# A change to a kernel

A Trainium2 kernel in raw Bass. Each change is traced through the code before it is run; then its result is given, and at the end why.

## The inputs

The reference program's inputs, by name, type and shape:

~~~text
x: float32 [4, 1024, 256]
ctx_768: float32 [4, 77, 192]
L0_attn_w_attn: float32 [768, 256]
L0_attn_w_proj: float32 [256, 256]
L0_xattn_Wq: float32 [256, 1024]
L0_xattn_Wk: float32 [192, 1024]
L0_xattn_Wv: float32 [192, 1024]
L0_xattn_Wo: float32 [1024, 256]
L0_xattn_bo: float32 [256]
L0_ffn_w_gate: float32 [1024, 256]
L0_ffn_w_up: float32 [1024, 256]
L0_ffn_w_down: float32 [256, 1024]
L1_attn_W: float32 [784, 256]
L1_xattn_Wq: float32 [256, 512]
L1_xattn_Wk: float32 [192, 512]
L1_xattn_Wv: float32 [192, 512]
L1_xattn_Wo: float32 [512, 256]
L1_xattn_bo: float32 [256]
L1_ffn_w_gate: float32 [704, 256]
L1_ffn_w_up: float32 [704, 256]
L1_ffn_w_down: float32 [256, 704]
~~~

## The kernel

This version passes the check below. Parts that the changes do not touch are left out, as marked.

~~~python
from contextlib import ExitStack
import numpy as np
import concourse.bass as bass
from concourse import mybir
F32 = mybir.dt.float32
BF16 = mybir.dt.bfloat16
I32 = mybir.dt.int32
ALU = mybir.AluOpType
ACT = mybir.ActivationFunctionType
AX = mybir.AxisListType
P = 128
BATCH, T, C = 4, 1024, 256
NT = T // P
CC = C // P
H, D = 16, 16
HALF = 512
TPB = HALF // P
HG = 4
NG = H // HG
VW = 32
M, DC, DH = 77, 192, 64
KC = DC // 2
XHEADS = (16, 8)
FF0, FF1, BLK = 1024, 704, 16
EPS_LN = 1e-5
EPS_POW = 1e-7
NEG = -1e30
ROUND = 1.5 * 2.0 ** 23
ROUND_FP4 = 1.5 * 2.0 ** 22
RSQRT_BITS = float(0x5F3759DF)
BELOW = 1.0 - 2.0 ** -24
PARTS_Q = (0, 0, 0, 1, 1, 2)
PARTS_K = (0, 1, 2, 0, 1, 0)
NP6 = len(PARTS_Q)
ALIBI_ROWS = 6
MAX_ROW = ALIBI_ROWS + NP6 * D
L0_ROWS = MAX_ROW + 3
L1_ROWS = NP6 * D
def truncated_parts(v, n):
    rest, out = np.asarray(v, np.float64), []
    for _ in range(n):
        hi = (rest.astype(np.float32).view(np.uint32) & np.uint32(0xFFFF0000)).view(np.float32)
        out.append((hi.view(np.uint32) >> np.uint32(16)).astype(np.uint16))
        rest = rest - hi
    return out
# ... lines 46 to 49 left out
    one = np.full((H, T), 0x3F80, np.uint16)
# ... lines 51 to 61 left out
class Engines:
    def __init__(self, nc, ctx):
        self.engine = {"tensor": nc.tensor, "vector": nc.vector, "scalar": nc.scalar, "gpsimd": nc.gpsimd,
                       "sync": nc.sync}
        self.done = {e: ctx.enter_context(nc.semaphore(f"{e}_done")) for e in self.engine if e != "sync"}
        self.value = {}
        self.waited = {e: {} for e in self.engine}
    def wait(self, engine, *waits):
        for w in waits:
            if w is None:
                continue
            sem, value = w
            if self.waited[engine].get(id(sem), 0) >= value:
                continue
            self.waited[engine][id(sem)] = value
            self.engine[engine].wait_ge(sem, value)
    def emit(self, engine, instruction, *waits, signal=True):
        self.wait(engine, *waits)
        issued = instruction(self.engine[engine])
        if not signal:
            return None
        sem = self.done[engine]
        self.value[id(sem)] = self.value.get(id(sem), 0) + 1
        issued.then_inc(sem, 1)
        return sem, self.value[id(sem)]
    def dma(self, dst, src, sem, *waits, engine="sync"):
        self.wait(engine, *waits)
        self.value[id(sem)] = self.value.get(id(sem), 0) + 16
        self.engine[engine].dma_start(dst, src).then_inc(sem, 16)
        return sem, self.value[id(sem)]
class Ring:
    def __init__(self, buffers):
        self.buffers, self.free = buffers, [None] * len(buffers)
        self.idle = list(range(len(buffers)))
    def take(self):
        at = self.idle.pop(0)
        return self.buffers[at], self.free[at], at
    def release(self, at, last_reader):
        self.free[at] = last_reader
        self.idle.append(at)
def merged(*streams):
    live = [[g, total / pace, 0.0] for g, total, pace in streams]
    while live:
        s = min(live, key=lambda x: x[2] / x[1])
        try:
            cost = next(s[0])
            s[2] += cost
            yield cost
        except StopIteration:
            live.remove(s)
def staggered(tiles, lag):
    tiles, live = list(tiles), []
    while tiles or live:
        if tiles and (not live or (len(live) == 1 and live[0][1] >= lag)):
            live.append([tiles.pop(0), 0])
        for one in list(live):
            try:
                cost = next(one[0])
                one[1] += 1
                yield cost
            except StopIteration:
                live.remove(one)
def build(nc, x, ctxt, w, consts, out):
    ctx = ExitStack()
    with ctx:
        eng = Engines(nc, ctx)
        emit, dma = eng.emit, eng.dma
        def sb(name, shape, dt=F32):
            return ctx.enter_context(nc.sbuf_tensor(name, shape, dt))
        def sem(name):
            return ctx.enter_context(nc.semaphore(name))
        def scratch(name, shape, dt):
            return nc.dram_tensor(name, shape, dt, kind="Internal").ap()
        banks = [ctx.enter_context(nc.psum_tensor(f"bank{i}", [P, HALF], F32)) for i in range(8)]
# ... lines 136 to 138 left out
        X = sb("X", [P, BATCH, NT, C])
# ... lines 140 to 144 left out
        SQ = [sb(f"SQ{i}", [P, HG, T], BF16) for i in range(2)]
        SK = [sb(f"SK{i}", [P, HG, T], BF16) for i in range(2)]
        V = sb("V", [P, NT, H, VW])
# ... lines 148 to 150 left out
        NPR = 8
# ... lines 152 to 157 left out
        Y = sb("Y", [P, NT, C])
# ... lines 159 to 168 left out
        G = sb("G", [H, T])
# ... lines 170 to 173 left out
        NPAIR = NT * (NT - 1) // 2
# ... lines 175 to 185 left out
        ARENA = 9344
        arena = sb("arena", [P, ARENA])
        class Arena:
            def __init__(self):
                self.at = 0
# ... lines 191 to 203 left out
        LOADS_B = "gpsimd"
# ... lines 205 to 249 left out
        def layer_norm_stats(b, s):
            m = ln_mem[s]
            for t in range(NT):
                st = emit("vector", lambda e, t=t: e.bn_stats(m["stats"][:, t, :], X[:, b, t, :]),
                          x_written[b], m["last"])
            for t in range(NT):
                ag = emit("vector", lambda e, t=t: e.bn_aggr(m["mv"][:, t, :], m["stats"][:, t, :]), st)
            var = m["mv"][:, :, 1:2].rearrange("p t o -> p (t o)")
            ve = emit("vector", lambda e: e.tensor_scalar(m["v"][:, :], var, EPS_LN, None, ALU.add), ag)
            yi, vi = m["y"][:, :].bitcast(I32), m["v"][:, :].bitcast(I32)
            y = emit("vector", lambda e: e.tensor_scalar(yi, vi, 1, None, ALU.logical_shift_right), ve)
            y = emit("vector", lambda e: e.tensor_scalar(yi, yi, -1.0, RSQRT_BITS, ALU.mult, ALU.add), y)
            for _ in range(4):
                a = emit("vector", lambda e: e.tensor_tensor(m["t"][:, :], m["y"][:, :], m["y"][:, :], ALU.mult), y)
                a = emit("vector", lambda e: e.scalar_tensor_tensor(
                    m["t"][:, :], m["t"][:, :], -0.5, m["v"][:, :], ALU.mult, ALU.mult), a)
                y = emit("vector", lambda e: e.scalar_tensor_tensor(
                    m["y"][:, :], m["t"][:, :], 1.5, m["y"][:, :], ALU.add, ALU.mult), a)
            return y
        def normed(b, s, t, n, dst, stats, *waits):
            m = ln_mem[s]
            for i in range(n):
                done = emit("vector", lambda e, i=i: e.tensor_scalar(
                    dst[:, i, :], X[:, b, t + i, :], m["mv"][:, t + i, 0:1], m["y"][:, t + i:t + i + 1],
                    ALU.subtract, ALU.mult), stats, *waits)
            m["last"] = done
            return done
        def normed_transposed(b, s, dst, dst_free):
            stats = layer_norm_stats(b, s)
            yield 0
# ... lines 280 to 475 left out
        def exponentials(b, g):
            i = g % 2
            for half in range(2):
                q_end = (half + 1) * HALF
                out_bank = out_banks[half]
                waiting = []
                def weigh(kt, q0, width, ready, probs, last):
                    for h in range(HG):
                        mm = emit("tensor", lambda e, h=h: e.matmul(
                            out_bank[h * VW:(h + 1) * VW, HALF - width:HALF], V[:, kt, g * HG + h, :],
                            probs[h][0][:, 0:width], start=kt == 0, stop=last),
                            ready[h], v_ready[0], out_bank_free[half])
                        prob.release(probs[h][1], mm)
                    return mm
                keys = (half + 1) * TPB
                for kt in range(keys):
# ... lines 492 to 495 left out
                    for h in range(HG):
# ... lines 497 to 510 left out
                        probs.append((pr, pi))
                        if h == HG // 2 - 1 and waiting:
                            weigh(*waiting.pop(), False)
                        yield 0.85 * width
                    waiting.append((kt, q0, width, ready, probs))
                last = weigh(*waiting.pop(), True)
                yield from normalised(0, b, g, half, last)
            slot_free[i] = last
            V_free[0] = last
        def normalised(l, b, g, half, last):
            ot, ot_free, oi = outT.take()
            cp = emit("scalar", lambda e: e.activation(ot[:, :], out_banks[half][:, :], ACT.Copy), last, ot_free)
# ... lines 523 to 566 left out
        def powers(b, g):
            i = g % 2
            for half in range(2):
# ... lines 570 to 600 left out
                for h in range(HG):
                    decay[h] = diagonal_decays(h)
                    yield 300
                def weigh(kt, q0, width, ready, probs, diag):
                    c0 = HALF - width
                    for h in range(HG):
# ... lines 607 to 626 left out
                squaring = []
                def square(pr, pi, width, ab, kt, diag, h, ready):
                    sq = emit("scalar", lambda e: e.activation(
                        pr[:, 0:width], pr[:, 0:width], ACT.Square, bias=EPS_POW / 2, scale=0.5), ab)
                    dg = None
                    if diag:
                        n = kt - tiles[0]
                        dg = emit("gpsimd", lambda e: e.tensor_tensor(
                            pr[:, 0:P], pr[:, 0:P], decays[h][:, n * P:(n + 1) * P], ALU.mult), sq, decay[h])
                        decays_free[h] = dg
                    ready.append((sq, dg))
                for kt in range((half + 1) * TPB):
                    q0 = max(half * HALF, kt * P)
                    width = q_end - q0
                    diag = kt in tiles
                    ready, probs = [], []
                    for h in range(HG):
                        bank, free, at = ring.take()
                        mm = emit("tensor", lambda e, h=h, bank=bank: e.matmul(
                            bank[:, 0:width], SK[i][0:L1_ROWS, h, kt * P:(kt + 1) * P],
                            SQ[i][0:L1_ROWS, h, q0:q_end], start=True, stop=True), free, *operands_here[g])
                        pr, pr_free, pi = prob.take()
                        if h % 2:
                            ab = emit("vector", lambda e, bank=bank, pr=pr: e.tensor_scalar(
                                pr[:, 0:width].bitcast(I32), bank[:, 0:width].bitcast(I32), 0x7FFFFFFF, None,
                                ALU.bitwise_and), mm, pr_free)
                        else:
                            ab = emit("scalar", lambda e, bank=bank, pr=pr: e.activation(
# ... lines 655 to 659 left out
                        probs.append((pr, pi))
                        if h == HG // 2 and waiting:
                            weigh(*waiting.pop())
                        yield 0.85 * width
                    waiting.append((kt, q0, width, ready, probs, diag))
                square(*squaring.pop())
                last = weigh(*waiting.pop())
                first = 1 if half == 0 else 0
                oc, oc_free, ci = outT.take()
# ... lines 669 to 733 left out
        def cross_attention_weights(l, tail=False):
# ... lines 735 to 738 left out
            VB = a([2, 2, BATCH * M])
# ... lines 740 to 747 left out
            def load_w(j):
                i, cols = j % 2, slice(j * P, (j + 1) * P)
                for dst, name in ((wk, "Wk"), (wv, "Wv")):
                    dma(dst[0:KC, i], w[pre + name][:, cols].rearrange("(c p) n -> p c n", p=KC), s_xw[i], w_free[i],
                        *free)
                dma(wq[:, i], w[pre + "Wq"][cols, :], s_xw[i])
                return dma(wo[:, i], w[pre + "Wo"][cols, :], s_xw[i])
# ... lines 755 to 829 left out
        def cross_attention(l, b):
# ... lines 831 to 836 left out
            A, VO = a([CC, rows]), a([nk, C])
# ... lines 838 to 850 left out
            prob_free, pT_free, xT_free = [None, None], [None], [None]
            written = []
            def tile(t):
                i = t % 2
                xn, xn_free, xi = ln_mem["b"]["xn"].take()
                nready = normed(b, "b", t, 1, xn, stats, xn_free)
                bias_on = emit("gpsimd", lambda e: e.tensor_tensor(
                    X[:, b, t, :], X[:, b, t, :], bias, ALU.add), nready, here)
                yield 50
                bank, bfree, at = ring.take()
                for c in range(CC):
                    tr = emit("tensor", lambda e, c=c: e.transpose(
                        bank[:, c * P:(c + 1) * P], xn[:, 0, c * P:(c + 1) * P], ident[:, :]), nready, bfree,
                        signal=c == CC - 1)
                ln_mem["b"]["xn"].release(xi, tr)
                cx = emit("scalar", lambda e: e.activation(
                    xT, bank[:, 0:C].rearrange("p (c q) -> p c q", c=CC), ACT.Copy), tr, xT_free[0], *free)
                ring.release(at, cx)
                yield 200
                for h0, n in groups:
                    bank, bfree, at = ring.take()
                    cols = slice(h0 * M, (h0 + n) * M)
                    for c in range(CC):
                        mm = emit("tensor", lambda e, c=c: e.matmul(
                            bank[:, 0:n * M], xT[:, c, :], A[:, c, cols], start=c == 0, stop=c == CC - 1),
                            cx, bfree, here, signal=c == CC - 1)
                    sc = bank[:, 0:n * M].rearrange("p (h m) -> p h m", h=n)
                    m1 = emit("vector", lambda e: e.tensor_reduce(
                        mx[:, i, h0:h0 + n], sc, op=ALU.max, axis=AX.X), mm, *free, prob_free[i])
# ... lines 880 to 884 left out
                    yield 1300
                xT_free[0] = mm
                ex = emit("scalar", lambda e: e.activation(prob_x[i], prob_x[i], ACT.Exp), sub)
                yield 100
                pv = prob_x[i].rearrange("p (h m) -> p h m", h=nh)
                su = emit("vector", lambda e: e.tensor_reduce(rs[:, i], pv, op=ALU.add, axis=AX.X), ex)
                rc = emit("vector", lambda e: e.reciprocal(rs[:, i], rs[:, i]), su)
                nm = emit("gpsimd", lambda e: e.tensor_tensor(
                    pv, pv, rs[:, i].unsqueeze(2).to_broadcast([P, nh, M]), ALU.mult), rc)
                yield 100
                yield 0
                for k0 in range(0, nk, TPB):
                    n = min(TPB, nk - k0)
                    bank, bfree, at = ring.take()
# ... lines 899 to 921 left out
                pT_free[0] = mm
                on = emit("vector", lambda e: e.tensor_tensor(
                    X[:, b, t, :], X[:, b, t, :], bank[:, 0:C], ALU.add), mm, bias_on)
                written.append(on)
                ring.release(at, on)
                yield 430 * nk
            yield from staggered((tile(t) for t in range(NT)), 6)
            x_written[b] = written[-1]
            arena_free[0] = (mm_last(), x_written[b])
        def mm_last():
            s = eng.done["tensor"]
            return s, eng.value[id(s)]
        def ternary_weights():
# ... lines 935 to 938 left out
            for n, (name, width) in enumerate((("w_gate", FF0), ("w_up", FF0), ("w_down", C))):
# ... lines 940 to 955 left out
                yield 500
            arena_free[0] = (last, tern_ready[0])
        tern_ready = [None]
        def bitlinear_ffn(b):
            a = Arena()
            free = arena_free[0] or ()
            xq_f, xq, xT = a([2, C]), a([2, C], BF16), a([2, CC, P], BF16)
            sig, hid = a([FF0]), a([2, FF0])
            gu_w, down_w = a([2, CC, FF0], BF16), a([FF0 // P, C], BF16)
            dma(gu_w, tern_dram[0:2].rearrange("a p (c n) -> p a c n", c=CC), s_phase_w, tern_ready[0], *free,
                engine=LOADS_B)
            here = dma(down_w, tern_dram[2].rearrange("p (k n) -> p k n", n=C), s_phase_w, engine=LOADS_B)
            hq, hT = a([2, FF0], BF16), a([2, FF0 // P, P], BF16)
            sc = a([2, 8])
            stats = layer_norm_stats(b, "b")
            xT_free, hid_free, hT_free, hq_free, xq_free = ([None, None] for _ in range(5))
            sc_free, sig_free, written = [None, None], [None], []
            def quantised(src, tmp, dst, si, *waits):
                am = emit("vector", lambda e: e.tensor_reduce(si[:, 0:1], src, op=ALU.max, axis=AX.X,
                                                              apply_absolute_value=True), *waits)
                am = emit("vector", lambda e: e.tensor_scalar(si[:, 0:1], si[:, 0:1], 1e-5, None, ALU.max), am)
                iv = emit("vector", lambda e: e.reciprocal(si[:, 1:2], si[:, 0:1]), am)
                iv = emit("vector", lambda e: e.tensor_scalar(si[:, 1:2], si[:, 1:2], 127.0, None, ALU.mult), iv)
                q = emit("vector", lambda e: e.tensor_scalar(tmp, src, si[:, 1:2], ROUND, ALU.mult, ALU.add), iv)
                return emit("vector", lambda e: e.tensor_scalar(dst, tmp, ROUND, 127.0, ALU.subtract, ALU.min), q)
            def tile(t):
                i = t % 2
                xn, xn_free, xi = ln_mem["b"]["xn"].take()
                nready = normed(b, "b", t, 1, xn, stats, xn_free)
                si = sc[:, i]
                q = quantised(xn[:, 0, :], xq_f[:, i], xq[:, i], si, nready, *free, xq_free[i], sc_free[i])
                ln_mem["b"]["xn"].release(xi, q)
                g2 = emit("vector", lambda e: e.tensor_scalar(
                    si[:, 2:3], si[:, 0:1], tern_scale[:, 0:1], 0.5 / 127.0, ALU.mult, ALU.mult), tern_ready[0], q)
                us = emit("vector", lambda e: e.tensor_scalar(
                    si[:, 3:4], si[:, 0:1], tern_scale[:, 1:2], 1.0 / 127.0, ALU.mult, ALU.mult))
                us = emit("vector", lambda e: e.tensor_tensor(si[:, 3:4], si[:, 3:4], si[:, 2:3], ALU.mult), us)
                yield 50
                bank, bfree, at = ring.take()
                bv = bank[:, 0:P].bitcast(BF16)
                for c in range(CC):
                    tr = emit("tensor", lambda e, c=c: e.transpose(
                        bv[:, c * P:(c + 1) * P], xq[:, i, c * P:(c + 1) * P], ident_bf[:, :]), q, bfree,
                        masks_ready, signal=c == CC - 1)
                xq_free[i] = tr
                cx = emit("scalar", lambda e: e.activation(
                    xT[:, i], bv.rearrange("p (c q) -> p c q", c=CC), ACT.Copy), tr, xT_free[i], *free)
                ring.release(at, cx)
                yield 200
                for half in range(2):
                    cols = slice(half * HALF, (half + 1) * HALF)
                    bank_g, gfree, g_at = ring.take()
                    for c in range(CC):
                        mm = emit("tensor", lambda e, c=c: e.matmul(
                            bank_g[:, :], xT[:, i, c, :], gu_w[:, 0, c, cols], start=c == 0, stop=c == CC - 1),
                            cx, gfree, here, signal=c == CC - 1)
                    th = emit("scalar", lambda e: e.activation(
                        sig[:, cols], bank_g[:, :], ACT.Tanh, scale=si[:, 2:3]), mm, g2, sig_free[0], *free)
                    yield 450
                    gg = emit("vector", lambda e: e.scalar_tensor_tensor(
                        hid[:, i, cols], sig[:, cols], 1.0, bank_g[:, :], ALU.add, ALU.mult), th, hid_free[i])
                    ring.release(g_at, gg)
                    bank_u, ufree, u_at = ring.take()
                    for c in range(CC):
                        mm = emit("tensor", lambda e, c=c: e.matmul(
                            bank_u[:, :], xT[:, i, c, :], gu_w[:, 1, c, cols], start=c == 0, stop=c == CC - 1),
                            ufree, signal=c == CC - 1)
                    hu = emit("vector", lambda e: e.scalar_tensor_tensor(
                        hid[:, i, cols], bank_u[:, :], si[:, 3:4], hid[:, i, cols], ALU.mult, ALU.mult), mm, gg, us)
                    ring.release(u_at, hu)
                    yield 450
                xT_free[i] = mm
                hr = quantised(hid[:, i], sig, hq[:, i], si, hu, hq_free[i], th)
                hid_free[i] = sig_free[0] = hr
                ds = emit("vector", lambda e: e.tensor_scalar(
                    si[:, 5:6], si[:, 0:1], tern_scale[:, 2:3], 1.0 / 127.0, ALU.mult, ALU.mult))
                yield 50
                yield 0
                bank, bfree, at = ring.take()
                bh = bank[:, :].bitcast(BF16)
                for k in range(FF0 // P):
                    tr = emit("tensor", lambda e, k=k: e.transpose(
                        bh[:, k * P:(k + 1) * P], hq[:, i, k * P:(k + 1) * P], ident_bf[:, :]), hr, bfree,
                        signal=k == FF0 // P - 1)
                hq_free[i] = tr
                cp = emit("scalar", lambda e: e.activation(
                    hT[:, i], bh.rearrange("p (k q) -> p k q", q=P), ACT.Copy), tr, hT_free[i], *free)
                ring.release(at, cp)
                yield 600
                bank, bfree, at = ring.take()
                for k in range(FF0 // P):
                    mm = emit("tensor", lambda e, k=k: e.matmul(
                        bank[:, 0:C], hT[:, i, k, :], down_w[:, k, :], start=k == 0, stop=k == FF0 // P - 1),
                        cp, bfree, signal=k == FF0 // P - 1)
                hT_free[i] = mm
                on = emit("vector", lambda e: e.scalar_tensor_tensor(
                    X[:, b, t, :], bank[:, 0:C], si[:, 5:6], X[:, b, t, :], ALU.mult, ALU.add), mm, ds)
                written.append(on)
                sc_free[i] = on
                ring.release(at, on)
                yield 900
            yield from staggered((tile(t) for t in range(NT)), 5)
            x_written[b] = written[-1]
            arena_free[0] = (mm_last(), x_written[b])
        def fp4(src, n, dst, tmp1, tmp2, amax, ready, dst_free):
            nb = n // BLK
            blocks = src.rearrange("p (k d) -> p k d", d=BLK)
            am = emit("vector", lambda e: e.tensor_reduce(amax[:, 0, 0:nb], blocks, op=ALU.max, axis=AX.X,
                                                          apply_absolute_value=True), *ready)
            am = emit("vector", lambda e: e.tensor_scalar(amax[:, 0, 0:nb], amax[:, 0, 0:nb], 1.0 / 6.0, 1e-12,
                                                          ALU.mult, ALU.max), am)
            iv = emit("vector", lambda e: e.reciprocal(amax[:, 1, 0:nb], amax[:, 0, 0:nb]), am)
            xs = emit("gpsimd", lambda e: e.tensor_tensor(
                tmp1.rearrange("p (k d) -> p k d", d=BLK), blocks,
                amax[:, 1, 0:nb].unsqueeze(2).to_broadcast([P, nb, BLK]), ALU.mult), iv)
            yield 50
            ex = emit("vector", lambda e: e.tensor_scalar(
                tmp2.bitcast(I32), tmp1.bitcast(I32), 0x7F800000, None, ALU.bitwise_and), xs)
            ex = emit("vector", lambda e: e.tensor_scalar(tmp2, tmp2, 1.0, ROUND_FP4, ALU.max, ALU.mult), ex)
            ad = emit("vector", lambda e: e.scalar_tensor_tensor(tmp1, tmp1, BELOW, tmp2, ALU.mult, ALU.add), ex)
            q = emit("vector", lambda e: e.tensor_tensor(tmp1, tmp1, tmp2, ALU.subtract), ad)
            qs = emit("gpsimd", lambda e: e.tensor_tensor(
                dst.rearrange("p (k d) -> p k d", d=BLK), tmp1.rearrange("p (k d) -> p k d", d=BLK),
                amax[:, 0, 0:nb].unsqueeze(2).to_broadcast([P, nb, BLK]), ALU.mult), q, *dst_free)
            yield 50
            return qs
        def fp4_weights():
            a = Arena()
            free = arena_free[0] or ()
            raw = a([FF1])
            q, t1, t2, amax = a([FF1]), a([FF1]), a([FF1]), a([2, FF1 // BLK])
            tr_sb = a([2, HALF])
            last, stored = None, [None, None]
            nst = 0
            tiles = []
            for n, name in enumerate(("w_gate", "w_up")):
                for r0 in range(0, FF1, P):
                    tiles.append((name, r0, min(P, FF1 - r0), C, n))
            for r0 in range(0, C, P):
                tiles.append(("w_down", r0, P, FF1, 2))
            tr = None
            for name, r0, rows, width, n in tiles:
                here = dma(raw[0:rows, 0:width], w["L1_ffn_" + name][r0:r0 + rows, :], s_ffw, last, *free)
                if rows < P:
                    pad = emit("vector", lambda e, rows=rows, width=width: e.memset(raw[rows:, 0:width], 0.0), last)
                else:
                    pad = None
                last = yield from fp4(raw[:, 0:width], width, q[:, 0:width], t1[:, 0:width], t2[:, 0:width], amax,
                           (here, pad, last, *free), (tr,))
                for k0 in range(0, width, HALF):
                    nk = -(-min(HALF, width - k0) // P)
                    bank, bfree, at = ring.take()
                    i = nst % 2
                    for k in range(nk):
                        m = min(P, width - k0 - k * P)
                        tr = emit("tensor", lambda e, k=k, m=m, k0=k0, bank=bank, rows=rows: e.transpose(
                            bank[0:m, k * P:k * P + rows], q[0:rows, k0 + k * P:k0 + k * P + m],
                            ident[0:rows, 0:rows]), last, bfree, consts_here, signal=k == nk - 1)
                    for k in range(nk):
                        m = min(P, width - k0 - k * P)
                        cp = emit("scalar", lambda e, k=k, m=m, i=i, bank=bank, rows=rows: e.activation(
                            tr_sb[0:m, i, k * P:k * P + rows], bank[0:m, k * P:k * P + rows], ACT.Copy),
                            tr, stored[i], *free)
                    ring.release(at, cp)
                    for k in range(nk):
                        m = min(P, width - k0 - k * P)
                        src = tr_sb[0:m, i, k * P:k * P + rows]
                        if n < 2:
                            dst = fp4_gu_dram[k0 // P + k, :, n * FF1 + r0:n * FF1 + r0 + rows]
                        else:
                            dst = fp4_down_dram[k0 + k * P:k0 + k * P + m, r0:r0 + rows]
                        stored[i] = dma(dst, src, s_x_store[i], cp)
                    nst += 1
                yield 600
            fp4_stored[0] = tuple(stored)
            arena_free[0] = (tr, last) + tuple(stored)
        fp4_stored = [None]
        def fp4_ffn(b):
            a = Arena()
            free = arena_free[0] or ()
            nk = -(-FF1 // P)
            gu, dn = a([CC, 2 * FF1]), a([nk, C])
            xq, xT = a([C]), a([CC, P])
            xt1, xt2 = a([C]), a([C])
            hid, t2, sig = a([2, FF1]), a([FF1]), a([FF1])
            hT = a([nk, P])
            amax, amax_h = a([2, C // BLK]), a([2, FF1 // BLK])
            dma(gu, fp4_gu_dram.rearrange("c p n -> p c n"), s_phase_w, *free, *fp4_stored[0], engine=LOADS_B)
            full = FF1 // P
            dma(dn[:, 0:full], fp4_down_dram[0:full * P].rearrange("(k p) c -> p k c", p=P), s_phase_w,
                engine=LOADS_B)
            here = dma(dn[0:FF1 - full * P, full], fp4_down_dram[full * P:, :], s_phase_w, engine=LOADS_B)
            stats = layer_norm_stats(b, "b")
            hid_free, written = [None, None], []
            xq_free, xT_free, hT_free, sig_used, x_used = [None], [None], [None], [None], [None]
            groups = [(0, FF1 // 2), (FF1 // 2, FF1 // 2)]
            def tile(t):
                i = t % 2
                xn, xn_free, xi = ln_mem["b"]["xn"].take()
                nready = normed(b, "b", t, 1, xn, stats, xn_free)
                q = yield from fp4(xn[:, 0, :], C, xq, xt1, xt2, amax, (nready, x_used[0], *free), (xq_free[0],))
                x_used[0] = q
                ln_mem["b"]["xn"].release(xi, q)
                bank, bfree, at = ring.take()
                for c in range(CC):
                    tr = emit("tensor", lambda e, c=c: e.transpose(
                        bank[:, c * P:(c + 1) * P], xq[:, c * P:(c + 1) * P], ident[:, :]), q, bfree,
                        signal=c == CC - 1)
                xq_free[0] = tr
                cx = emit("scalar", lambda e: e.activation(
                    xT, bank[:, 0:C].rearrange("p (c q) -> p c q", c=CC), ACT.Copy), tr, xT_free[0], *free)
                ring.release(at, cx)
                yield 200
                for c0, n in groups:
                    cols = slice(c0, c0 + n)
                    bank_g, gfree, g_at = ring.take()
                    for c in range(CC):
                        mm = emit("tensor", lambda e, c=c: e.matmul(
                            bank_g[:, 0:n], xT[:, c, :], gu[:, c, cols], start=c == 0, stop=c == CC - 1),
                            cx, gfree, here, signal=c == CC - 1)
                    th = emit("scalar", lambda e: e.activation(
                        sig[:, cols], bank_g[:, 0:n], ACT.Tanh, scale=0.5), mm, sig_used[0], *free)
                    yield 3.4 * n
                    gg = emit("vector", lambda e: e.scalar_tensor_tensor(
                        hid[:, i, cols], sig[:, cols], 1.0, bank_g[:, 0:n], ALU.add, ALU.mult), th, hid_free[i])
                    ring.release(g_at, gg)
                    bank_u, ufree, u_at = ring.take()
                    for c in range(CC):
                        mm = emit("tensor", lambda e, c=c: e.matmul(
                            bank_u[:, 0:n], xT[:, c, :], gu[:, c, FF1 + c0:FF1 + c0 + n], start=c == 0,
                            stop=c == CC - 1), ufree, signal=c == CC - 1)
                    hu = emit("vector", lambda e: e.scalar_tensor_tensor(
                        hid[:, i, cols], bank_u[:, 0:n], 0.5, hid[:, i, cols], ALU.mult, ALU.mult), mm, gg)
                    ring.release(u_at, hu)
                    yield 3.4 * n
                xT_free[0] = mm
                hr = yield from fp4(hid[:, i], FF1, hid[:, i], sig, t2, amax_h, (hu, sig_used[0]), ())
                sig_used[0] = hr
                for k0 in range(0, nk, TPB):
                    n = min(TPB, nk - k0)
                    bank, bfree, at = ring.take()
                    for k in range(n):
                        m = min(P, FF1 - (k0 + k) * P)
                        tr = emit("tensor", lambda e, k=k, m=m: e.transpose(
                            bank[0:m, k * P:(k + 1) * P], hid[:, i, (k0 + k) * P:(k0 + k) * P + m], ident[:, :]),
# ... lines 1201 to 1205 left out
                    if fulls < n:
                        m = FF1 - (k0 + fulls) * P
                        cp = emit("scalar", lambda e: e.activation(
                            hT[0:m, k0 + fulls, :], bank[0:m, fulls * P:n * P], ACT.Copy))
                    ring.release(at, cp)
                    yield 300
                hid_free[i] = tr
                bank, bfree, at = ring.take()
                for k in range(nk):
                    m = min(P, FF1 - k * P)
                    mm = emit("tensor", lambda e, k=k, m=m: e.matmul(
                        bank[:, 0:C], hT[0:m, k, :], dn[0:m, k, :], start=k == 0, stop=k == nk - 1),
                        cp, bfree, signal=k == nk - 1)
                hT_free[0] = mm
                on = emit("vector", lambda e: e.tensor_tensor(
                    X[:, b, t, :], X[:, b, t, :], bank[:, 0:C], ALU.add), mm)
                written.append(on)
                ring.release(at, on)
                yield 430 * nk
            yield from staggered((tile(t) for t in range(NT)), 6)
            x_written[b] = written[-1]
            arena_free[0] = (mm_last(), x_written[b])
        def after_attention(l, b):
            yield from cross_attention(l, b)
            yield from (bitlinear_ffn(b) if l == 0 else fp4_ffn(b))
            if l == 1:
                dma(out[b].rearrange("(t p) c -> p t c", p=P), X[:, b, :, :], s_out, x_written[b])
        def prepare():
            yield from ternary_weights()
            yield from cross_attention_weights(0)
        def prepare_later():
            yield from cross_attention_weights(1)
            yield from fp4_weights()
        def chain(*gens):
            for g in gens:
                yield from g
        A0, A1 = 140000, 110000
        for _ in merged((self_attention(0, 0), A0, 1.0), (prepare(), 55000, 1.0)):
# ... lines 1244 to 1258 left out
        for _ in after_attention(1, BATCH - 1):
# ... lines 1260 to 1262 left out
def kernel(**inputs):
# ... lines 1264 to 1276 left out
    for key, a in arrays.items():
        ap = nc.dram_tensor(key, a.shape, _mybir.dt.from_np(a.dtype), kind="ExternalInput").ap()
        aps[key] = ap.bitcast(BF16) if a.dtype == _np.uint16 else ap
    out = nc.dram_tensor("out_x", (BATCH, T, C), F32, kind="ExternalOutput").ap()
# ... lines 1281 to 1286 left out
~~~

## The check

Each version is built for the chip and then run in the instruction-level simulator with its race detector on. The run must end, and the outputs must be finite and agree with the reference within bounds. A version can fail by a data race, a semaphore race, a deadlock, NaN or inf, wrong values, a read of memory that it has not written, or a refusal by the build. The simulator fills memory that was never written with NaN and refuses most reads of bytes that still belong to an earlier tile.

## Change 1, to the kernel above

~~~diff
--- before.py
+++ after.py
@@ -99,6 +99,7 @@
     def release(self, at, last_reader):
         self.free[at] = last_reader
         self.idle.append(at)
+TOTALS = []
 def merged(*streams):
     live = [[g, total / pace, 0.0] for g, total, pace in streams]
     while live:
@@ -109,18 +110,20 @@
             yield cost
         except StopIteration:
             live.remove(s)
-def staggered(tiles, lag):
-    tiles, live = list(tiles), []
-    while tiles or live:
-        if tiles and (not live or (len(live) == 1 and live[0][1] >= lag)):
-            live.append([tiles.pop(0), 0])
-        for one in list(live):
-            try:
-                cost = next(one[0])
-                one[1] += 1
-                yield cost
-            except StopIteration:
-                live.remove(one)
+            TOTALS.append((s[1], s[2]))
+def pipelined(tiles, stages):
+    tiles = list(tiles)
+    left = [sum(1 for _ in stages)] * len(tiles)
+    for step in range(len(tiles) + max(behind for _, behind in stages)):
+        for _, behind in stages:
+            t = step - behind
+            if 0 <= t < len(tiles):
+                left[t] -= 1
+                for cost in tiles[t]:
+                    if cost is None:
+                        break
+                    yield cost
+    assert not any(left)
 def build(nc, x, ctxt, w, consts, out):
     ctx = ExitStack()
     with ctx:
@@ -646,7 +649,7 @@
                             bank[:, 0:width], SK[i][0:L1_ROWS, h, kt * P:(kt + 1) * P],
                             SQ[i][0:L1_ROWS, h, q0:q_end], start=True, stop=True), free, *operands_here[g])
                         pr, pr_free, pi = prob.take()
-                        if h % 2:
+                        if h:
                             ab = emit("vector", lambda e, bank=bank, pr=pr: e.tensor_scalar(
                                 pr[:, 0:width].bitcast(I32), bank[:, 0:width].bitcast(I32), 0x7FFFFFFF, None,
                                 ALU.bitwise_and), mm, pr_free)
@@ -856,7 +859,7 @@
                 nready = normed(b, "b", t, 1, xn, stats, xn_free)
                 bias_on = emit("gpsimd", lambda e: e.tensor_tensor(
                     X[:, b, t, :], X[:, b, t, :], bias, ALU.add), nready, here)
-                yield 50
+                yield None
                 bank, bfree, at = ring.take()
                 for c in range(CC):
                     tr = emit("tensor", lambda e, c=c: e.transpose(
@@ -867,6 +870,7 @@
                     xT, bank[:, 0:C].rearrange("p (c q) -> p c q", c=CC), ACT.Copy), tr, xT_free[0], *free)
                 ring.release(at, cx)
                 yield 200
+                yield None
                 for h0, n in groups:
                     bank, bfree, at = ring.take()
                     cols = slice(h0 * M, (h0 + n) * M)
@@ -885,14 +889,13 @@
                     yield 1300
                 xT_free[0] = mm
                 ex = emit("scalar", lambda e: e.activation(prob_x[i], prob_x[i], ACT.Exp), sub)
-                yield 100
+                yield None
                 pv = prob_x[i].rearrange("p (h m) -> p h m", h=nh)
                 su = emit("vector", lambda e: e.tensor_reduce(rs[:, i], pv, op=ALU.add, axis=AX.X), ex)
                 rc = emit("vector", lambda e: e.reciprocal(rs[:, i], rs[:, i]), su)
                 nm = emit("gpsimd", lambda e: e.tensor_tensor(
                     pv, pv, rs[:, i].unsqueeze(2).to_broadcast([P, nh, M]), ALU.mult), rc)
-                yield 100
-                yield 0
+                yield None
                 for k0 in range(0, nk, TPB):
                     n = min(TPB, nk - k0)
                     bank, bfree, at = ring.take()
@@ -925,7 +928,7 @@
                 written.append(on)
                 ring.release(at, on)
                 yield 430 * nk
-            yield from staggered((tile(t) for t in range(NT)), 6)
+            yield from pipelined((tile(t) for t in range(NT)), ((2, 2), (1, 1), (0, 0), (3, 2), (4, 3)))
             x_written[b] = written[-1]
             arena_free[0] = (mm_last(), x_written[b])
         def mm_last():
@@ -959,17 +962,17 @@
         def bitlinear_ffn(b):
             a = Arena()
             free = arena_free[0] or ()
-            xq_f, xq, xT = a([2, C]), a([2, C], BF16), a([2, CC, P], BF16)
+            xq_f, xq, xT = a([C]), a([2, C], BF16), a([2, CC, P], BF16)
             sig, hid = a([FF0]), a([2, FF0])
             gu_w, down_w = a([2, CC, FF0], BF16), a([FF0 // P, C], BF16)
             dma(gu_w, tern_dram[0:2].rearrange("a p (c n) -> p a c n", c=CC), s_phase_w, tern_ready[0], *free,
                 engine=LOADS_B)
             here = dma(down_w, tern_dram[2].rearrange("p (k n) -> p k n", n=C), s_phase_w, engine=LOADS_B)
-            hq, hT = a([2, FF0], BF16), a([2, FF0 // P, P], BF16)
-            sc = a([2, 8])
+            hq, hT = a([2, FF0], BF16), a([FF0 // P, P], BF16)
+            sc = a([4, 8])
             stats = layer_norm_stats(b, "b")
-            xT_free, hid_free, hT_free, hq_free, xq_free = ([None, None] for _ in range(5))
-            sc_free, sig_free, written = [None, None], [None], []
+            xT_free, hid_free, hq_free, xq_free = ([None, None] for _ in range(4))
+            sc_free, sig_free, hT_free, written = [None] * 4, [None, None], [None], []
             def quantised(src, tmp, dst, si, *waits):
                 am = emit("vector", lambda e: e.tensor_reduce(si[:, 0:1], src, op=ALU.max, axis=AX.X,
                                                               apply_absolute_value=True), *waits)
@@ -982,15 +985,15 @@
                 i = t % 2
                 xn, xn_free, xi = ln_mem["b"]["xn"].take()
                 nready = normed(b, "b", t, 1, xn, stats, xn_free)
-                si = sc[:, i]
-                q = quantised(xn[:, 0, :], xq_f[:, i], xq[:, i], si, nready, *free, xq_free[i], sc_free[i])
+                si = sc[:, t % 4]
+                q = quantised(xn[:, 0, :], xq_f, xq[:, i], si, nready, *free, xq_free[i], sc_free[t % 4])
                 ln_mem["b"]["xn"].release(xi, q)
                 g2 = emit("vector", lambda e: e.tensor_scalar(
                     si[:, 2:3], si[:, 0:1], tern_scale[:, 0:1], 0.5 / 127.0, ALU.mult, ALU.mult), tern_ready[0], q)
                 us = emit("vector", lambda e: e.tensor_scalar(
                     si[:, 3:4], si[:, 0:1], tern_scale[:, 1:2], 1.0 / 127.0, ALU.mult, ALU.mult))
                 us = emit("vector", lambda e: e.tensor_tensor(si[:, 3:4], si[:, 3:4], si[:, 2:3], ALU.mult), us)
-                yield 50
+                yield None
                 bank, bfree, at = ring.take()
                 bv = bank[:, 0:P].bitcast(BF16)
                 for c in range(CC):
@@ -1002,6 +1005,7 @@
                     xT[:, i], bv.rearrange("p (c q) -> p c q", c=CC), ACT.Copy), tr, xT_free[i], *free)
                 ring.release(at, cx)
                 yield 200
+                yield None
                 for half in range(2):
                     cols = slice(half * HALF, (half + 1) * HALF)
                     bank_g, gfree, g_at = ring.take()
@@ -1010,7 +1014,7 @@
                             bank_g[:, :], xT[:, i, c, :], gu_w[:, 0, c, cols], start=c == 0, stop=c == CC - 1),
                             cx, gfree, here, signal=c == CC - 1)
                     th = emit("scalar", lambda e: e.activation(
-                        sig[:, cols], bank_g[:, :], ACT.Tanh, scale=si[:, 2:3]), mm, g2, sig_free[0], *free)
+                        sig[:, cols], bank_g[:, :], ACT.Tanh, scale=si[:, 2:3]), mm, g2, sig_free[half], *free)
                     yield 450
                     gg = emit("vector", lambda e: e.scalar_tensor_tensor(
                         hid[:, i, cols], sig[:, cols], 1.0, bank_g[:, :], ALU.add, ALU.mult), th, hid_free[i])
@@ -1023,14 +1027,16 @@
                     hu = emit("vector", lambda e: e.scalar_tensor_tensor(
                         hid[:, i, cols], bank_u[:, :], si[:, 3:4], hid[:, i, cols], ALU.mult, ALU.mult), mm, gg, us)
                     ring.release(u_at, hu)
+                    sig_free[half] = gg
                     yield 450
+                    if half == 0:
+                        yield None
                 xT_free[i] = mm
-                hr = quantised(hid[:, i], sig, hq[:, i], si, hu, hq_free[i], th)
-                hid_free[i] = sig_free[0] = hr
+                hr = quantised(hid[:, i], hid[:, i], hq[:, i], si, hu, hq_free[i])
+                hid_free[i] = hr
                 ds = emit("vector", lambda e: e.tensor_scalar(
                     si[:, 5:6], si[:, 0:1], tern_scale[:, 2:3], 1.0 / 127.0, ALU.mult, ALU.mult))
-                yield 50
-                yield 0
+                yield None
                 bank, bfree, at = ring.take()
                 bh = bank[:, :].bitcast(BF16)
                 for k in range(FF0 // P):
@@ -1039,25 +1045,26 @@
                         signal=k == FF0 // P - 1)
                 hq_free[i] = tr
                 cp = emit("scalar", lambda e: e.activation(
-                    hT[:, i], bh.rearrange("p (k q) -> p k q", q=P), ACT.Copy), tr, hT_free[i], *free)
+                    hT, bh.rearrange("p (k q) -> p k q", q=P), ACT.Copy), tr, hT_free[0], *free)
                 ring.release(at, cp)
                 yield 600
+                yield None
                 bank, bfree, at = ring.take()
                 for k in range(FF0 // P):
                     mm = emit("tensor", lambda e, k=k: e.matmul(
-                        bank[:, 0:C], hT[:, i, k, :], down_w[:, k, :], start=k == 0, stop=k == FF0 // P - 1),
+                        bank[:, 0:C], hT[:, k, :], down_w[:, k, :], start=k == 0, stop=k == FF0 // P - 1),
                         cp, bfree, signal=k == FF0 // P - 1)
-                hT_free[i] = mm
+                hT_free[0] = mm
                 on = emit("vector", lambda e: e.scalar_tensor_tensor(
                     X[:, b, t, :], bank[:, 0:C], si[:, 5:6], X[:, b, t, :], ALU.mult, ALU.add), mm, ds)
                 written.append(on)
-                sc_free[i] = on
+                sc_free[t % 4] = on
                 ring.release(at, on)
                 yield 900
-            yield from staggered((tile(t) for t in range(NT)), 5)
+            yield from pipelined((tile(t) for t in range(NT)), ((2, 2), (4, 3), (3, 2), (5, 3), (1, 1), (0, 0)))
             x_written[b] = written[-1]
             arena_free[0] = (mm_last(), x_written[b])
-        def fp4(src, n, dst, tmp1, tmp2, amax, ready, dst_free):
+        def fp4(src, n, dst, tmp1, tmp2, amax, ready, dst_free, between=50):
             nb = n // BLK
             blocks = src.rearrange("p (k d) -> p k d", d=BLK)
             am = emit("vector", lambda e: e.tensor_reduce(amax[:, 0, 0:nb], blocks, op=ALU.max, axis=AX.X,
@@ -1068,7 +1075,7 @@
             xs = emit("gpsimd", lambda e: e.tensor_tensor(
                 tmp1.rearrange("p (k d) -> p k d", d=BLK), blocks,
                 amax[:, 1, 0:nb].unsqueeze(2).to_broadcast([P, nb, BLK]), ALU.mult), iv)
-            yield 50
+            yield between
             ex = emit("vector", lambda e: e.tensor_scalar(
                 tmp2.bitcast(I32), tmp1.bitcast(I32), 0x7F800000, None, ALU.bitwise_and), xs)
             ex = emit("vector", lambda e: e.tensor_scalar(tmp2, tmp2, 1.0, ROUND_FP4, ALU.max, ALU.mult), ex)
@@ -1077,7 +1084,7 @@
             qs = emit("gpsimd", lambda e: e.tensor_tensor(
                 dst.rearrange("p (k d) -> p k d", d=BLK), tmp1.rearrange("p (k d) -> p k d", d=BLK),
                 amax[:, 0, 0:nb].unsqueeze(2).to_broadcast([P, nb, BLK]), ALU.mult), q, *dst_free)
-            yield 50
+            yield between
             return qs
         def fp4_weights():
             a = Arena()
@@ -1135,8 +1142,7 @@
             free = arena_free[0] or ()
             nk = -(-FF1 // P)
             gu, dn = a([CC, 2 * FF1]), a([nk, C])
-            xq, xT = a([C]), a([CC, P])
-            xt1, xt2 = a([C]), a([C])
+            xq, xT, xt2 = a([C]), a([CC, P]), a([C])
             hid, t2, sig = a([2, FF1]), a([FF1]), a([FF1])
             hT = a([nk, P])
             amax, amax_h = a([2, C // BLK]), a([2, FF1 // BLK])
@@ -1147,13 +1153,13 @@
             here = dma(dn[0:FF1 - full * P, full], fp4_down_dram[full * P:, :], s_phase_w, engine=LOADS_B)
             stats = layer_norm_stats(b, "b")
             hid_free, written = [None, None], []
-            xq_free, xT_free, hT_free, sig_used, x_used = [None], [None], [None], [None], [None]
+            xq_free, xT_free, hT_free, h_used, x_used, sig_free = [None], [None], [None], [None], [None], [None, None]
             groups = [(0, FF1 // 2), (FF1 // 2, FF1 // 2)]
             def tile(t):
                 i = t % 2
                 xn, xn_free, xi = ln_mem["b"]["xn"].take()
                 nready = normed(b, "b", t, 1, xn, stats, xn_free)
-                q = yield from fp4(xn[:, 0, :], C, xq, xt1, xt2, amax, (nready, x_used[0], *free), (xq_free[0],))
+                q = yield from fp4(xn[:, 0, :], C, xq, xn[:, 0, :], xt2, amax, (nready, x_used[0], *free), (xq_free[0],), None)
                 x_used[0] = q
                 ln_mem["b"]["xn"].release(xi, q)
                 bank, bfree, at = ring.take()
@@ -1166,6 +1172,7 @@
                     xT, bank[:, 0:C].rearrange("p (c q) -> p c q", c=CC), ACT.Copy), tr, xT_free[0], *free)
                 ring.release(at, cx)
                 yield 200
+                yield None
                 for c0, n in groups:
                     cols = slice(c0, c0 + n)
                     bank_g, gfree, g_at = ring.take()
@@ -1174,7 +1181,7 @@
                             bank_g[:, 0:n], xT[:, c, :], gu[:, c, cols], start=c == 0, stop=c == CC - 1),
                             cx, gfree, here, signal=c == CC - 1)
                     th = emit("scalar", lambda e: e.activation(
-                        sig[:, cols], bank_g[:, 0:n], ACT.Tanh, scale=0.5), mm, sig_used[0], *free)
+                        sig[:, cols], bank_g[:, 0:n], ACT.Tanh, scale=0.5), mm, sig_free[c0 > 0], *free)
                     yield 3.4 * n
                     gg = emit("vector", lambda e: e.scalar_tensor_tensor(
                         hid[:, i, cols], sig[:, cols], 1.0, bank_g[:, 0:n], ALU.add, ALU.mult), th, hid_free[i])
@@ -1187,10 +1194,13 @@
                     hu = emit("vector", lambda e: e.scalar_tensor_tensor(
                         hid[:, i, cols], bank_u[:, 0:n], 0.5, hid[:, i, cols], ALU.mult, ALU.mult), mm, gg)
                     ring.release(u_at, hu)
+                    sig_free[c0 > 0] = gg
                     yield 3.4 * n
+                    if c0 == 0:
+                        yield None
                 xT_free[0] = mm
-                hr = yield from fp4(hid[:, i], FF1, hid[:, i], sig, t2, amax_h, (hu, sig_used[0]), ())
-                sig_used[0] = hr
+                hr = yield from fp4(hid[:, i], FF1, hid[:, i], hid[:, i], t2, amax_h, (hu, h_used[0]), (), None)
+                h_used[0] = hr
                 for k0 in range(0, nk, TPB):
                     n = min(TPB, nk - k0)
                     bank, bfree, at = ring.take()
@@ -1210,6 +1220,7 @@
                     ring.release(at, cp)
                     yield 300
                 hid_free[i] = tr
+                yield None
                 bank, bfree, at = ring.take()
                 for k in range(nk):
                     m = min(P, FF1 - k * P)
@@ -1222,7 +1233,8 @@
                 written.append(on)
                 ring.release(at, on)
                 yield 430 * nk
-            yield from staggered((tile(t) for t in range(NT)), 6)
+            yield from pipelined((tile(t) for t in range(NT)),
+                                 ((3, 2), (5, 3), (4, 2), (2, 1), (0, 0), (6, 3), (1, 0), (7, 3)))
             x_written[b] = written[-1]
             arena_free[0] = (mm_last(), x_written[b])
         def after_attention(l, b):
~~~

### Trace

1. Hunks in order.
 - `TOTALS` list, appended in `merged` when a stream ends. Host-side only.
 - `staggered` becomes `pipelined(tiles, stages)`: a `None` yield ends a segment, and each stage is a (label, steps behind) pair.
 - `powers`: `if h % 2` becomes `if h`, so h = 2 takes its magnitude on `vector`.
 - `cross_attention`: `None` cuts; stages `((2,2),(1,1),(0,0),(3,2),(4,3))`. Touches xn, xT, mx, prob_x, rs, pT.
 - `bitlinear_ffn`: `xq_f` and `hT` become single, `sc` has four rows, `sig_free` is kept per half, second quantisation is in place in `hid`; six stages.
 - `fp4`: parameter `between`, yielded at both cuts.
 - `fp4_ffn`: `xt1` gone (tmp1 is xn), tmp1 of the second call is `hid[:, i]`, `sig_used` split into `h_used` and `sig_free`; eight stages.

2. `pipelined` mechanics. `for cost in tiles[t]` breaks at a `None`; the generator stays referenced by the list, so the break does not close it and the next loop resumes after that yield. With 8 tiles and maximum lag 3, `step` runs 0..10. The stage label is never used to choose a segment; a tile simply advances once per visit, so the visits of one tile must come in label order. `None` never leaves `pipelined`, and `fp4_weights` keeps `between=50`, so `s[2] += cost` in `merged` always gets numbers.

3. Segment counts against `assert not any(left)`. That assert counts visits only. Cross has 4 cuts, hence 5 segments for 5 stages. Bitlinear has cuts after `us`, after 200, after half 0, after `ds`, after 600: 5 cuts, 6 segments, 6 stages. fp4 has two cuts in the first `fp4`, one after 200, one after group 0, two in the second `fp4`, one after `hid_free`: 7 cuts, 8 segments, 8 stages. Visits of one tile in fp4: step t gives 0 then 1, t+1 gives 2, t+2 gives 3 then 4, t+3 gives 5, 6, 7. The order matches the labels.

4. `powers`. Does h = 2 on `vector` lose a wait? The new branch waits `mm, pr_free`, and returns `ab` just as for h = 1 and 3. Bitwise AND on I32 views of both operands has the same shape and widths as before, and VectorE may read one PSUM tensor input. Lines 655 to 659 are left out; the changed branch itself carries its own waits.

5. `cross_attention`. xn is taken in segment 0 and released in segment 1; at step s segment 1 of tile s-1 precedes segment 0 of tile s, so one buffer at most is out. xT is single: `cx` of t at step t+1 waits `xT_free[0]`, set by segment 2 of t-1 earlier in that step. For `mx`/`prob_x[i]`, segment 2 of t at step t+2 needs tile t-2's segment 4, visited at step t+1. Part of the prob_x and pT handling (880 to 884, 899 to 921) is left out. Every bank is taken and released within one segment.

6. `bitlinear_ffn`. Step order is segments 2(t-2), 4(t-3), 3(t-2), 5(t-3), 1(t-1), 0(t).
 - `hT` single: `cp` of t at step t+3 waits `hT_free[0]`, set by segment 5 of t-1 at step t+2.
 - `sc[:, t % 4]`: segment 0 of t=4 at step 4; `on` of tile 0 is at step 3. `sc_free[0]` is set.
 - `xT[:, i]`: tile 2 at step 3 needs tile 0's segment 3, at step 2.
 - `xq[:, i]`: tile 2 at step 2 needs tile 0's segment 1, at step 1.
 - `hq[:, i]`: tile 2's segment 3 at step 4; tile 0's segment 4 was at step 3.
 - `hid` in place: written and read on `vector` with each step waiting on the last; `hid_free[i] = hr`.
 - `sig` halves: `th` waits `sig_free[half] = gg` of the previous tile. `sig` is no longer a temporary, so `gg` is its only reader.
 - `xq_f` single: written by `vector`, whose previous reader lies below the `nready` value waited for.

7. `fp4_ffn`, input side. tmp1 is xn, which is also `blocks`: `xs` rewrites elementwise in place after `am` has read it (`iv` follows `am`). xn is released with `qs`, its last reader. `x_used[0] = q` is executed at the start of segment 2 of t-1, at step t, and segment 0 of t follows it in the list (`(2,1),(0,0)`). So the `amax` write of tile t does wait for `qs` of t-1. `xq_free` and `xT_free` are likewise set before use: segment 4 (t-1) comes before segment 2 (t) at step t+1.

8. `fp4_ffn`, hidden side. `hid[:, i]`: `gg` of tile 2 at step 4 waits `hid_free[0]`, set in segment 6 of tile 0 at step 3. `sig` is covered as in step 6. Now `amax_h`, one buffer for all tiles: is `h_used[0]` set before the next tile reads it?
 - Setter: `hr = yield from fp4(...)` then `h_used[0] = hr`. `fp4` emits `qs`, then does `yield between`, here `None`. That cut ends segment 5; the return and the assignment run only when segment 6 resumes.
 - Reader: `(hu, h_used[0])` is evaluated in segment 4, after group 1.

9. Step 3 by hand, in list order: 3 of tile 1, 5 of tile 0, 4 of tile 1, 2 of tile 2, 0 of tile 3, 6 of tile 0, 1 of tile 3, 7 of tile 0. Segment 5 of tile 0 issues `ex, ex, ad, q` on `vector` and `qs` on `gpsimd`, which reads `amax_h[:, 0, 0:44]`. Segment 4 of tile 1 then evaluates `h_used[0]`: still `None`, because segment 6 of tile 0 is two places later. At step 4 segment 4 of tile 2 sees tile 0's value where tile 1's is needed; the lag of one tile holds to tile 7.

10. Does anything else order `am` of tile 1, a `tensor_reduce` writing `amax_h[:, 0, 0:44]`, after `qs` of tile 0? Its wait is `hu` of tile 1, on `vector`. `hu` rests on `mm`, `gg`, `th`; these rest on xT, banks, `sig_free`, and `hid_free[1]`, none downstream of `qs` of tile 0. The consumers of that `qs` are the transposes of segment 6, issued later. `vector` waited for `xs` of tile 0 (in `ex`), a lower `gpsimd` count than `qs`. The Trainium skill's overview states that the engines run in parallel and synchronise only through semaphores, so the queue order of `vector` says nothing about `gpsimd`. The second `am` (`ALU.mult, ALU.max`) rewrites the same bytes too. This is a write against an unordered read.

11. Does t2 share the fault? `ex` of tile 1 in segment 5 follows `q` of tile 0, the last reader, on `vector` behind semaphores already waited. It is clean. `amax_h[:, 1]` is read by `xs` of tile 0, which `vector` waited for. Only row 0 is exposed.

12. Could another stream hide it? `after_attention(1, BATCH - 1)` is iterated alone at the end, so `vector` gets no foreign `gpsimd` wait there. No deadlock shows in the printed lines, since every wait names an instruction already issued; arenas shrink apart from 16 words of `sc`.

13. Weighing. The accesses in steps 4 to 7 are covered as far as the printed lines go. The missing edge on `amax_h` is independent of schedule for a detector based on ordering. Wrong values would follow only if `qs` were actually late. The forecast is a data race between `qs` of one tile and `am` of the next in `fp4_ffn`.

Verdict before the run: it fails with a data race (chance of passing: 5 in 100).

### Result

The version failed with a data race.

~~~text
RaceCondition: Single-core race (core 0)
WRITE(arena) without proper synchronization with prior op READ(arena) which is Pool instruction #478, but this WRITE is only synchronized with Pool instructions through #476.
Prior Instruction I-22247 :  PL TensorTensor wait:S[vector_done]>=3064 out=[dt.float32@arena_set+5120:[[9344, 128], [1, 704]]] in=[dt.float32@arena_set+5120:[[9344, 128], [1, 704]], dt.float32@arena_set+8736:[[9344, 128], [1, 44], [0, 16]]] op=AluOpType.mult  update:S[gpsimd_done]++1
Current Instruction I-22341 : DVE TensorReduce wait:S[vector_done]>=3069 out=[dt.float32@arena_set+8736:[[9344, 128], [1, 44]]] in=[dt.float32@arena_set+5824:[[9344, 128], [16, 44], [1, 16]]] op=AluOpType.max axis=AxisListType.X apply_absolute_value=True  update:S[vector_done]++1
~~~

## Trying a fix

Steps 8 to 10 found it: Pool #478 (I-22247) is tile 0's `qs`, reading `amax_h` at 8736; I-22341 is tile 1's first `am`, covered only through #476. Two parity copies of `amax_h` keep the stage order; each copy's `h_used[i]` is set a step before reuse.

~~~diff
--- before.py
+++ after.py
@@ -1146,5 +1146,5 @@
             hid, t2, sig = a([2, FF1]), a([FF1]), a([FF1])
             hT = a([nk, P])
-            amax, amax_h = a([2, C // BLK]), a([2, FF1 // BLK])
+            amax, amax_h = a([2, C // BLK]), a([2, 2, FF1 // BLK])
             dma(gu, fp4_gu_dram.rearrange("c p n -> p c n"), s_phase_w, *free, *fp4_stored[0], engine=LOADS_B)
             full = FF1 // P
@@ -1154,5 +1154,5 @@
             stats = layer_norm_stats(b, "b")
             hid_free, written = [None, None], []
-            xq_free, xT_free, hT_free, h_used, x_used, sig_free = [None], [None], [None], [None], [None], [None, None]
+            xq_free, xT_free, hT_free, h_used, x_used, sig_free = [None], [None], [None], [None, None], [None], [None, None]
             groups = [(0, FF1 // 2), (FF1 // 2, FF1 // 2)]
             def tile(t):
@@ -1200,6 +1200,6 @@
                         yield None
                 xT_free[0] = mm
-                hr = yield from fp4(hid[:, i], FF1, hid[:, i], hid[:, i], t2, amax_h, (hu, h_used[0]), (), None)
-                h_used[0] = hr
+                hr = yield from fp4(hid[:, i], FF1, hid[:, i], hid[:, i], t2, amax_h[:, i], (hu, h_used[i]), (), None)
+                h_used[i] = hr
                 for k0 in range(0, nk, TPB):
                     n = min(TPB, nk - k0)
~~~

Tile t's segment 4 runs at step t+2; tile t-2's segment 6 sets `h_used[i]` at step t+1, so `am` waits for the last reader of its copy. The arena grows by 88 words, from 8824 to 8912 of 9344. Both rows stay within one copy. The sole `xq`, `xT`, `t2` and `hT` buffers hold by the printed order. The left-out lines, and any fault this race hid, remain the main risk. Chance of passing: 88 in 100.

The patched version passed the check.

The race is gone and the check ran to its end; the patched version was not run on a chip. The patch cures the fault without adding order between adjacent tiles, and gives up 88 words of arena. Reuse of a copy two tiles later is ordered. `x_used[0] = q` also follows a cut, but the listing of `(2, 1)` before `(0, 0)` sets it in time, so no second mend is due.

## Why change 1 failed

A wait can order only what the value recorded when its argument is evaluated covers; an unrecorded reader on another engine that this value does not cover stays unordered unless another wait covers it. The message shows this, and the Trainium skill's overview agrees: engines synchronise only by semaphores. In the passing kernel `sig_used[0]` held `hr` in time: with lag 6, the older tile had finished before the newer one reached its second `fp4`. A chip could overwrite scales still being read (not run).

The trace in hindsight. The forecast was right, and steps 8 to 10 decided it. Step 9 is false where it says "two places later": in the list, segment 4 is third and segment 6 is sixth, so three. Step 10's wait on `xs` of tile 0 "(in `ex`)" is misplaced: at step 2 the `ex` in segment 1 of tile 2 has already waited for a later Pool count, so `Engines.wait` skips it. `vector` is still ordered after that `xs`, and the finding stands. Step 5's bank claim rests in part on left-out lines. Step 12's doubt about a hiding stream is settled, since the race was reported. Step 11's finding on t2 holds, since `am` waits for `hu`, issued after `q`; the patched version passed with `t2` still single.

To carry over. When a generator pipeline is cut inside a helper, check that the assignment publishing its result runs before the segment that next reuses the buffer evaluates it as a wait, or that another wait orders that reuse, since a cut after the last instruction delays that assignment to the next visit.
